# A change to a kernel

A Trainium2 kernel in raw Bass. Each change is traced through the code before it is run; then its result is given, and at the end why.

## The inputs

From the reference program:

~~~python
kernel_name = 'mk_prb_d1_jaxref_r4_e641d0'
_drawn_inputs = setup_inputs
def setup_inputs(seed: int=0):
    np.random.seed(seed)
    _w = jnp.asarray
    def _L0_attn_setup():
        import jax, jax.numpy as jnp
        import numpy as np
        B, S, H, NH = (1, 1024, 256, 16)
        DH = H // NH
        def _split_heads(x):
            b, s, h = x.shape
            return jnp.transpose(x.reshape(b, s, NH, DH), (0, 2, 1, 3))
        key = jax.random.key(seed)
        ks = jax.random.split(key, 9)
        sc = 0.02
        return {'queries': jax.random.normal(ks[0], (B, S, H), jnp.float32), 'keys': jax.random.normal(ks[1], (B, S, H), jnp.float32), 'values': jax.random.normal(ks[2], (B, S, H), jnp.float32), 'Wq_w': jax.random.normal(ks[3], (H, H), jnp.float32) * sc, 'Wq_b': jax.random.normal(ks[4], (H,), jnp.float32) * sc, 'Wk_w': jax.random.normal(ks[5], (H, H), jnp.float32) * sc, 'Wk_b': jax.random.normal(ks[6], (H,), jnp.float32) * sc, 'Wv_w': jax.random.normal(ks[7], (H, H), jnp.float32) * sc, 'Wv_b': jax.random.normal(ks[8], (H,), jnp.float32) * sc}
    _L0_attn_in = _L0_attn_setup()
    def _L0_ffn_setup():
        import jax, jax.numpy as jnp
        import numpy as np
        MAX_VAL = 100.0
        key = jax.random.key(seed)
        k1, k2, k3 = jax.random.split(key, 3)
        B, S, D_IN, D_OUT = (4, 2048, 256, 256)
        x = jax.random.normal(k1, (B, S, D_IN), dtype=jnp.float32)
        weights = jax.random.normal(k2, (D_OUT, D_IN), dtype=jnp.float32)
        scale = jnp.ones((D_OUT,), dtype=jnp.float32)
        bias = jax.random.normal(k3, (D_OUT,), dtype=jnp.float32)
        return {'x': x, 'weights': weights, 'scale': scale, 'bias': bias}
    _L0_ffn_in = _L0_ffn_setup()
    _d = {'L0_attn_queries': _L0_attn_in['queries'], 'L0_attn_keys': _L0_attn_in['keys'], 'L0_attn_values': _L0_attn_in['values'], 'L0_attn_Wq_w': _L0_attn_in['Wq_w'], 'L0_attn_Wq_b': _L0_attn_in['Wq_b'], 'L0_attn_Wk_w': _L0_attn_in['Wk_w'], 'L0_attn_Wk_b': _L0_attn_in['Wk_b'], 'L0_attn_Wv_w': _L0_attn_in['Wv_w'], 'L0_attn_Wv_b': _L0_attn_in['Wv_b'], 'L0_ffn_weights': _L0_ffn_in['weights'], 'L0_ffn_scale': _L0_ffn_in['scale'], 'L0_ffn_bias': _L0_ffn_in['bias']}
    _x0 = _d['L0_attn_queries']
    _d['L0_attn_queries'] = jax.random.normal(jax.random.fold_in(jax.random.key(seed), 1), (16, 1024, 256), dtype=_x0.dtype)
    del _x0
    return _d
def setup_inputs(seed=0):
    import zlib
    import numpy as np
    out = dict(_drawn_inputs(seed))
    spreads = {'L0_ffn_scale': (1.0, 0.2)}
    factors = {'L0_attn_keys': 8.0,
     'L0_attn_values': 8.0,
     'L0_attn_Wq_w': 8.0,
     'L0_attn_Wq_b': 8.0,
     'L0_attn_Wk_w': 8.0,
     'L0_attn_Wk_b': 55.889,
     'L0_attn_Wv_w': 8.0,
     'L0_attn_Wv_b': 64.0}
    for name, (base, spread) in spreads.items():
        noise = np.random.default_rng([zlib.crc32(name.encode()), seed]).standard_normal(out[name].shape)
        drawn = base * np.exp(spread * noise) if base else spread * noise
        out[name] = jnp.asarray(drawn.astype(out[name].dtype))
    for name, factor in factors.items():
        out[name] = (out[name] * factor).astype(out[name].dtype)
    return out
~~~

## The kernel

This version passes the check below. Parts that the changes do not touch are left out, as marked.

~~~python
from contextlib import ExitStack
import concourse.bass as bass
from concourse import mybir
FP32 = mybir.dt.float32
BF16 = mybir.dt.bfloat16
FP32R = mybir.dt.float32r
ALU = mybir.AluOpType
ACT = mybir.ActivationFunctionType
AX = mybir.AxisListType
def attention_block(nc: bass.Bass, x, keys_t, values_t, wq_t, bq, wk_t, bk, wv_t, bv, wf_t, scale, bias, out):
    P = 128
    NB, S, H = x.shape
    T = keys_t.shape[1]
    NH = 16
    DH = H // NH
    EPS = 1e-5
    LIMIT = 100.0
    BANK = 512
    IC = H // P
    HALF = NH // 2
    GROUP = 4
    J = H * 4 // S * 4
    NST = S // P
    NTH = T // BANK
    NTC = T // P
    NA = S // BANK
    TERMS = (0, 0, 1)
    KTERMS = (0, 1, 0)
    KS = len(TERMS) * DH
    MROWS = 3
    KM = KS + MROWS
    SIDES = 2
    SIDE = P // SIDES
    PAIRS = HALF // SIDES
# ... lines 35 to 40 stand in the diff
    with ctx:
        def sb(name, shape, dt):
            return ctx.enter_context(nc.sbuf_tensor(name, shape, dt))
        def sem(name):
            return ctx.enter_context(nc.semaphore(name))
        recip_dram = nc.dram_tensor("recip", (HALF, S), FP32, kind="Internal").ap()
        kstack = sb("kstack", [P, NH // SIDES, T], FP32R)
        qstack = [sb(f"qstack{i}", [P, PAIRS, S], FP32R) for i in range(2)]
        kstack_f = kstack[:, :, :].bitcast(FP32)
        qstack_f = [q[:, :, :].bitcast(FP32) for q in qstack]
        vones = sb("vones", [P, NTC, NH, DH, 2], FP32)
        probs = sb("probs", [P, 2 * GROUP, 2 * BANK], FP32)
# ... lines 53 to 62 stand in the diff
        taken = sb("taken", [P, 2, BANK], FP32)
        fin = sb("fin", [P, 2, S], FP32)
        wq_sb = sb("wq_sb", [P, IC, H], FP32)
        wf_sb = sb("wf_sb", [P, IC, H], FP32)
        bias_parts = sb("bias_parts", [3, H], BF16)
        bias_ones = sb("bias_ones", [3, P], BF16)
        sums = sb("sums", [HALF * S // P, P], FP32)
        ident = sb("ident", [P, P], FP32)
# ... lines 71 to 77 left out
        rstd = sb("rstd", [P, NA, J], FP32)
        shift = sb("shift", [P, NA, J], FP32)
# ... lines 80 to 99 left out
        score_ps = [ctx.enter_context(nc.psum_tensor(f"score_ps{i}", [P, 2 * BANK], FP32)) for i in range(2)]
        value_ps = ctx.enter_context(nc.psum_tensor("value_ps", [P, BANK], FP32))
        RING = 3
        ring = [ctx.enter_context(nc.psum_tensor(f"ring{i}", [P, BANK], FP32)) for i in range(RING)]
# ... lines 104 to 112 left out
        s_ks = sem("s_ks")
# ... lines 114 to 122 left out
        s_stats = sem("s_stats")
        s_mv = sem("s_mv")
        s_rc = sem("s_rc")
        s_rstd = sem("s_rstd")
        s_xn = sem("s_xn")
        s_xT = sem("s_xT")
        s_xTc = sem("s_xTc")
        s_q = sem("s_q")
        s_qr = sem("s_qr")
        s_qc = sem("s_qc")
        s_split = sem("s_split")
# ... lines 134 to 139 stand in the diff
        s_mm = sem("s_mm")
        s_mx = sem("s_mx")
        s_mc = sem("s_mc")
        s_ms = sem("s_ms")
        s_mT = sem("s_mT")
        s_mrow = sem("s_mrow")
        s_rows = [sem(f"s_rows{i}") for i in range(2)]
        s_scores = sem("s_scores")
        s_probs = sem("s_probs")
# ... lines 149 to 158 left out
        def wait(eng, s, value):
            if not (isinstance(value, int) and value <= 0):
                eng.wait_ge(s, value)
        def quad_of(q):
            return q // (NA * NTC // 2), q // (NTC // 2) % NA, q % (NTC // 2)
        def unit_of(u):
            g, a, tp = quad_of(u // GROUP)
# ... lines 166 to 220 stand in the diff
            def load_x(b):
                sp.dma_start(xin[:, :, :, :], x[b].rearrange("(a p j) c -> p a j c", p=P, j=J)).then_inc(s_xin, 16)
            def stack_keys(oc):
                for side in range(SIDES):
                    for r, term in enumerate(KTERMS):
                        row = side * SIDE + r * DH
                        sp.dma_start(kstack_f[row:row + DH, oc * PAIRS:(oc + 1) * PAIRS, :],
                                     key_parts[term][side * SIDE:(side + 1) * SIDE, oc, :]).then_inc(s_kd, 16)
            def fixed(value):
                return value if isinstance(value, int) else sp.to_reg(value)
# ... lines 231 to 240 left out
            def load_queries(b, hh, g):
                for side in range(SIDES):
                    for pair in (2 * g, 2 * g + 1):
                        for r, term in enumerate(TERMS):
                            row = side * SIDE + r * DH
                            sp.dma_start(qstack_f[hh][row:row + DH, pair, :],
                                         parts[side * SIDE + pair:(side + 1) * SIDE:PAIRS, term, hh, :]
                                         ).then_inc(s_load[hh][g], 16)
            def gather(b, hh, a):
                before, now = fixed((b * 2 + hh) * 16), fixed(b * 8 + hh * 4 + a + 1)
                if a == 0:
                    wait(sp, s_out, before)
                sp.wait_ge(s_taken, now)
                g = a // NA
                for side in range(SIDES):
                    row = side * SIDE + g * 2 * DH
                    sp.dma_start(fin[row:row + 2 * DH, :, (a % NA) * BANK:(a % NA + 1) * BANK],
                                 taken[side * SIDE:(side + 1) * SIDE, a % 2, :]).then_inc(s_gather[a % 2], 16)
# ... lines 259 to 265 left out
            sp.dma_start(wq_sb[:, :, :], wq_t.rearrange("(c p) o -> p c o", p=P)).then_inc(s_wq, 16)
# ... lines 267 to 272 left out
            sp.wait_ge(s_ks, NA)
            sp.wait_ge(s_ones, 3)
            for oc in range(2):
                stack_keys(oc)
# ... lines 277 to 290 stand in the diff
                    spread_reciprocals(*last)
                    fb, fh = last
# ... lines 293 to 341 stand in the diff
                    pe.wait_ge(s_probs, b * 2 * UNITS + hh * UNITS + GROUP * (q + 1))
                    if tp == 0:
                        wait(pe, s_taken, b * 8 + hh * 4 + q // 4)
                for h4 in range(GROUP):
                    side, j = h4 // 2, h4 % 2
                    mm = pe.matmul(value_ps[h4 * 32:(h4 + 1) * 32, :],
                                   vones[:, 2 * tp + c, hh * HALF + side * PAIRS + 2 * g + j, :, :],
                                   probs[:, q % 2 * GROUP + c * 2 + j, side * BANK:(side + 1) * BANK],
                                   start=(tp == 0 and c == 0), stop=(tp == NTC // 2 - 1 and c == 1))
                if c == 1:
                    mm.then_inc(s_pv, 1)
            def maxima(b, hh, n, to):
                where = place(b, hh, n)
                if where is None:
                    assert to == len(users) % RING
                    users.append(users[-RING])
                    return
                nb, nh, side, pair, st, th = where
                if n % (TILES // 2) == 0:
                    pe.wait_ge(s_load[nh][pair // 2], nb * LOADS + LOADS)
                rows = slice(side * SIDE, side * SIDE + KS)
                ps = bank(b, to, s_mx, 2 * TILES, hh * TILES + n + 1)
                pe.matmul(ps[:, :], qstack[nh][rows, pair, st * P:(st + 1) * P],
                          kstack[rows, nh * PAIRS + pair, th * BANK:(th + 1) * BANK],
                          start=True, stop=True).then_inc(s_mm, 1)
            def turn_maxima(b, hh, to):
                ps = bank(b, to, s_mrow, 2, hh + 1)
                pe.wait_ge(s_ms, b * 2 + hh + 1)
                rows = ps[0:MROWS * HALF, :].bitcast(BF16)
                for st in range(NST):
                    mm = pe.transpose(rows[:, st * P:(st + 1) * P], mparts[:, st, :, :, :], identb[:, :])
# ... lines 373 to 398 stand in the diff
            for n, (a, oc, to) in enumerate(KEY_JOBS):
                ps = bank(-1, to, s_kr, 0, n + 1)
                for ic in range(IC):
                    mm = pe.matmul(ps[:, :], wk_sb[:, ic, oc * P:(oc + 1) * P],
                                   keys_sb[:, ic, a * BANK:(a + 1) * BANK],
                                   start=(ic == 0), stop=(ic == IC - 1))
                mm.then_inc(s_kp, 1)
            pe.wait_ge(s_id, 6)
            pe.wait_ge(s_wf, 48)
# ... lines 408 to 419 stand in the diff
                for i in range(2):
                    tc = 2 * n + i
                    dst = ps[:, i * H:(i + 1) * H]
                    pe.matmul(dst, ones_row, bv_row, start=True, stop=False)
                    for ic in range(IC):
                        mm = pe.matmul(dst, vals_sb[:, ic, tc * P:(tc + 1) * P], wv_sb[:, ic, :],
                                       start=False, stop=(ic == IC - 1))
                mm.then_inc(s_vp, 1)
# ... lines 428 to 518 stand in the diff
            def reduce_bank(b, hh, n, src):
                where = place(b, hh, n)
                if where is None:
                    return
                side, pair, st, th = where[2:]
                h = side * PAIRS + pair
                dve.wait_ge(s_mm, b * 2 * TILES + hh * TILES + n + 1)
                nc.vector.tensor_reduce(mx[:, st, h, th:th + 1], ring[src][:, :], AX.X, ALU.max).then_inc(s_mx, 1)
            def split_maxima(b, hh):
                step = b * 8 + hh * 4
                dve.wait_ge(s_mx, b * 2 * TILES + (hh + 1) * TILES)
                nc.vector.tensor_reduce(mneg[:, :, :], mx[:, :, :, :], AX.X, ALU.max, negate=True).then_inc(s_mc, 1)
                whole, rest = (m[:, :, :].rearrange("p t (s i) -> p t s i", s=SIDES) for m in (mneg, mrest))
                term = [mparts[:, :, :, k, :] for k in range(MROWS)]
                wait(dve, s_mT, b * 2 + hh)
                dve.wait_ge(s_mc, step + 1)
                nc.vector.tensor_copy(term[0], whole).then_inc(s_mc, 1)
                dve.wait_ge(s_mc, step + 2)
                nc.vector.tensor_tensor(rest, whole, term[0], ALU.subtract).then_inc(s_mc, 1)
                dve.wait_ge(s_mc, step + 3)
                nc.vector.tensor_copy(term[1], rest).then_inc(s_mc, 1)
                dve.wait_ge(s_mc, step + 4)
                nc.vector.tensor_tensor(term[2], rest, term[1], ALU.subtract).then_inc(s_ms, 1)
            def statistics(b, a, j):
                if (a, j) == (0, 0):
                    dve.wait_ge(s_xin, (b + 1) * 16 + 16)
# ... lines 545 to 565 stand in the diff
            def split_keys(a):
                high, low = (part[:, :, a * BANK:(a + 1) * BANK] for part in key_parts_r)
                dve.wait_ge(s_kr, 2 * a + 2)
                nc.vector.tensor_copy(high, key_proj[a]).then_inc(s_kc, 1)
                dve.wait_ge(s_kc, a + 1)
                nc.vector.tensor_tensor(low, key_proj[a], key_parts[0][:, :, a * BANK:(a + 1) * BANK],
                                        ALU.subtract).then_inc(s_ks, 1)
            nc.vector.memset(bias_ones[:, :], 1.0).then_inc(s_ones, 1)
            nc.vector.memset(kstack_f[:, 0:PAIRS, :], 1.0).then_inc(s_ones, 1)
            ROW_TILES = [(a, j) for a in range(NA) for j in range(J)]
            for a, j in ROW_TILES:
                statistics(-1, a, j)
            dve.wait_ge(s_stats, len(ROW_TILES))
# ... lines 579 to 581 left out
            nc.vector.tensor_scalar(sign_sb, wft_sb, 0.0, 2.0, ALU.is_ge, ALU.mult).then_inc(s_sg, 1)
# ... lines 583 to 587 left out
            nc.vector.tensor_copy(parts_bf[1], bias_row).then_inc(s_bs, 1)
            dve.wait_ge(s_bs, 3)
            nc.vector.tensor_tensor(parts_bf[2], bias_row, parts_bf[1], ALU.subtract).then_inc(s_bs, 1)
# ... lines 591 to 598 stand in the diff
                ins = nc.vector.tensor_tensor(wf_sb[:, ic, :], scale_ps, sign_sb[:, ic, :], ALU.mult)
            ins.then_inc(s_ws, 1)
# ... lines 601 to 633 stand in the diff
            def tt(dst, in0, in1, op):
                return nc.gpsimd.tensor_tensor(dst, in0, in1, op)
            ones_block = C_ONE.broadcast_to([P, 2 * BANK]).rearrange("p (o s) -> p o s", o=2)
            def root(b, a):
                step = (b + 1) * 16 + a * 8
                small = [c.broadcast_to([P, J]) for c in (C_EPS, C_MHALF, C_3HALF, C_MONE)]
# ... lines 640 to 642 left out
                tt(varp[:, :], meanvar[:, a, :, 1], eps, ALU.add).then_inc(s_rc, 1)
                pool.wait_ge(s_rc, step + 1)
                tt(r, varp[:, :], mhalf, ALU.pow).then_inc(s_rc, 1)
                pool.wait_ge(s_rc, step + 2)
                tt(newton[:, :], r, r, ALU.mult).then_inc(s_rc, 1)
                pool.wait_ge(s_rc, step + 3)
                tt(newton[:, :], newton[:, :], varp[:, :], ALU.mult).then_inc(s_rc, 1)
                pool.wait_ge(s_rc, step + 4)
                tt(newton[:, :], newton[:, :], mhalf, ALU.mult).then_inc(s_rc, 1)
                pool.wait_ge(s_rc, step + 5)
                tt(newton[:, :], newton[:, :], threehalf, ALU.add).then_inc(s_rc, 1)
                pool.wait_ge(s_rc, step + 6)
                tt(r, r, newton[:, :], ALU.mult).then_inc(s_rc, 1)
                pool.wait_ge(s_rc, step + 7)
# ... lines 657 to 662 stand in the diff
                        for g in range(2):
                            wait(pool, s_load[hh][g], (b + 1) * LOADS)
                cols = slice(a * BANK, (a + 1) * BANK)
                pool.wait_ge(s_qr, (b + 1) * 4 + a * 2 + 2)
                tt(parts_r[:, 0, :, cols], proj[:, :, :], ones_block, ALU.mult).then_inc(s_qc, 1)
                pool.wait_ge(s_qc, (b + 1) * 2 + a + 1)
                tt(parts_r[:, 1, :, cols], proj[:, :, :], parts[:, 0, :, cols], ALU.subtract).then_inc(s_split, 1)
            def base(b):
# ... lines 671 to 683 stand in the diff
                pool.wait_ge(s_spread, (b * 2 + hh + 1) * 16)
                tt(fin[:, 0, :], fin[:, 0, :], fin[:, 1, :], ALU.mult).then_inc(s_norm, 1)
                pool.wait_ge(s_norm, b * 2 + hh + 1)
                pool.wait_ge(s_bcopy, b * 16 + 16)
                tt(fin[:, 1, :].rearrange("p (a q j) -> p a q j", a=NA, j=J),
                   base_cur[:, hh, :].rearrange("p (a q j) -> p a q j", a=NA, j=J),
                   fin[:, 0, :].rearrange("p (a j q) -> p a q j", a=NA, j=J), ALU.add).then_inc(s_res, 1)
            nc.gpsimd.memset(kstack_f[:, PAIRS:, :], 1.0).then_inc(s_ones, 1)
            for i, value in enumerate((EPS, -0.5, 1.5, -1.0, 1.0)):
                ins = nc.gpsimd.memset(const[:, i:i + 1], value)
            ins.then_inc(s_id, 1)
            nc.gpsimd.memset(ident[:, :], 0.0).then_inc(s_id, 1)
# ... lines 696 to 698 left out
            for m in (ident, identb):
                nc.gpsimd.affine_select(out=m[:, :], in_=m[:, :], compare_op=ALU.not_equal, fill=1.0, base=0,
                                        pattern=[[-1, P]], channel_multiplier=1).then_inc(s_id, 1)
# ... lines 702 to 717 stand in the diff
def kernel(**inputs):
    import numpy as np
# ... lines 720 to 744 left out
~~~

## The check

Each version is built for the chip and then run in the instruction-level simulator with its race detector on. The run must end, and the outputs must be finite and agree with the reference within bounds. A version can fail by a data race, a semaphore race, a deadlock, NaN or inf, wrong values, a read of memory that it has not written, or a refusal by the build. The simulator fills memory that was never written with NaN and refuses most reads of bytes that still belong to an earlier tile. The race detector takes semaphore waits and drains, with what follows from them, as order. Queue order serves between TensorE's matmuls and transposes, except in the row-tile case below; on another engine it does not order a compute instruction's write after an earlier compute instruction's read, whatever the distance. It also counts as data races, when nothing orders them, two engines on one PSUM bank and 32-partition quadrant, reads included; two matmuls from different row tiles of one tiling mode into one bank and quadrant; and two Pool instructions in which different Q7 cores both read or both write the same 16 partitions, the cores being counted from each operand's start partition. A wait on an engine's compute instruction covers its earlier compute instructions. Most reads of SBUF or PSUM bytes last written under another tensor's name are refused, padding included.

## Change 1, to the kernel above

~~~diff
--- before.py
+++ after.py
@@ -35,6 +35,7 @@
     LOADS = SIDES * 2 * len(TERMS) * 16
     QUADS = HALF // GROUP * NA * (NTC // 2)
     UNITS = QUADS * GROUP
+    DUOS = UNITS // 2
     TILES = HALF * NST * NTH
     EXP_SCALE = float(DH) ** -0.5
     ctx = ExitStack()
@@ -53,10 +54,10 @@
         parts = sb("parts", [P, 2, 2, S], FP32)
         parts_r = parts[:, :, :, :].bitcast(FP32R)
         proj = sb("proj", [P, 2, BANK], FP32)
-        mrows = proj[0:MROWS * HALF, :, :].rearrange("p o s -> p (o s)")
+        mrows = sb("mrows", [MROWS * HALF, S], FP32)
         xin = sb("xin", [P, NA, J, H], FP32)
         xn = sb("xn", [P, NA, J, H], FP32)
-        xnT = sb("xnT", [P, IC, BANK], FP32)
+        xnT = sb("xnT", [P, NA, IC, BANK], FP32)
         dense = sb("dense", [P, NA, 2, BANK], FP32)
         base_new = sb("base_new", [P, NA, J * H], FP32)
         base_cur = sb("base_cur", [P, NA, J * H], FP32)
@@ -134,6 +135,8 @@
         s_load = [[sem(f"s_load{i}{g}") for g in range(2)] for i in range(2)]
         s_f = sem("s_f")
         s_dense = sem("s_dense")
+        s_clip = sem("s_clip")
+        s_nrm = sem("s_nrm")
         s_base = sem("s_base")
         s_badd = sem("s_badd")
         s_bcopy = sem("s_bcopy")
@@ -166,55 +169,42 @@
             return 2 * g + u % 2, a, 2 * tp + u % GROUP // 2
         def ring_order(jobs, first):
             return [(*job, (first + n) % RING) for n, job in enumerate(jobs)]
-        AHEAD = [(kind, a, i) for a in range(NA) for kind in ("turn", "project", "dense") for i in range(2)]
-        AHEAD_UNITS = [18 + i * 3 for i in range(len(AHEAD))]
-        AHEAD_TIME = {"turn": 0.25, "project": 0.95, "dense": 1.1}
-        LEAD = 12
-        ROWS_UNIT = 60
+        AHEAD = ([("turn", a, 0) for a in range(NA)] + [("project", a, i) for a in range(NA) for i in range(2)]
+                 + [("dense", a, i) for a in range(NA) for i in range(2)])
+        AHEAD_DUOS = [1, 3, 5, 7, 10, 12, 15, 18, 21, 24]
+        LEAD = 48
+        ROWS_DUO = 22
+        RECIP_UNIT = 14
         KEY_JOBS = ring_order([(n // 2, n % 2) for n in range(2 * NTH)], 0)
         SCALE_BANK = len(KEY_JOBS) % RING
-        FIRST_JOBS = ring_order(AHEAD, len(KEY_JOBS) + 1)
-        VALUE_JOBS = ring_order([(n,) for n in range(NTC // 2)], len(KEY_JOBS) + 1 + len(AHEAD))
-        assert (len(KEY_JOBS) + 1 + len(VALUE_JOBS)) % RING == 0 and len(AHEAD) % RING == 0 and LEAD % RING == 0
-        def ring_jobs(ahead):
-            weight = [1.0] * UNITS
-            if ahead:
-                weight[:20] = [0.75] * 20
-                for job, i in zip(AHEAD, AHEAD_UNITS):
-                    weight[i] += AHEAD_TIME[job[0]]
-            steps, n, order = [], LEAD, 0
-            for i in range(UNITS):
-                upto = LEAD + round(TILES * sum(weight[:i + 1]) / sum(weight))
-                jobs = [("max", k, 0) for k in range(n, upto)]
-                n = upto
-                if ahead:
-                    jobs += [job for job, at in zip(AHEAD, AHEAD_UNITS) if at == i]
-                if i == ROWS_UNIT:
-                    jobs.append(("rows", 0, 0))
-                steps.append([(*job, (order + k) % RING) for k, job in enumerate(jobs)])
-                order += len(jobs)
-            assert n == TILES + LEAD and order % RING == 0
-            return steps
-        LAST_BANK = [next(i for i, jobs in enumerate(ring_jobs(ahead)) if ("max", TILES - 1) in [j[:2] for j in jobs])
-                     for ahead in (False, True)]
-        assert max(LAST_BANK) < ROWS_UNIT
+        VALUE_JOBS = ring_order([(n,) for n in range(NTC // 2)], len(KEY_JOBS) + 1)
+        assert (len(KEY_JOBS) + 1 + len(VALUE_JOBS)) % RING == 0 and LEAD % RING == 0
+        assert (TILES + 1) % RING == 0 and (len(AHEAD) + UNITS) % 2 == 0 and TILES == 4 * DUOS
+        assert (TILES - LEAD) // 4 < ROWS_DUO
+        def duo_maxima(d):
+            return [(LEAD + 4 * d + k, (4 * d + k + (d > ROWS_DUO)) % RING) for k in range(4)]
+        ROWS_BANK = 4 * (ROWS_DUO + 1) % RING
+        def duo_job(d):
+            return (AHEAD[AHEAD_DUOS.index(d)], AHEAD_DUOS.index(d)) if d in AHEAD_DUOS else (None, None)
+        def score_tile(u, ahead):
+            return (u + (sum(d < u // 2 for d in AHEAD_DUOS) if ahead else 0)) % 2
         def place(b, hh, n):
             if n >= TILES:
                 if hh == 1 and isinstance(b, int) and b == NB - 1:
                     return None
                 b, hh, n = (b, 1, n - TILES) if hh == 0 else (b + 1, 0, n - TILES)
-            pair, st, th, side = n // (SIDES * NST * NTH), n // (SIDES * NTH) % NST, n // SIDES % NTH, 1 - n % SIDES
+            pair, st, th, side = n // (SIDES * NST * NTH), n // (SIDES * NTH) % NST, n // SIDES % NTH, n % SIDES
             return b, hh, side, pair, st, th
         def run(eng, half_step):
-            half_step(0, 0, None, None, False)
-            half_step(0, 1, (0, 0), None, True)
+            half_step(0, 0, True, None, None, True, False)
+            half_step(0, 1, True, (0, 0), None, False, True)
             with eng.Fori(1, NB - 1) as b:
-                half_step(b, 0, (b - 1, 1), (b - 1, 0), False)
-                half_step(b, 1, (b, 0), (b - 1, 1), True)
-            half_step(NB - 1, 0, (NB - 2, 1), (NB - 2, 0), False)
-            half_step(NB - 1, 1, (NB - 1, 0), (NB - 2, 1), False)
-            half_step(None, None, (NB - 1, 1), (NB - 1, 0), False)
-            half_step(None, None, None, (NB - 1, 1), False)
+                half_step(b, 0, True, (b - 1, 1), (b - 1, 0), True, False)
+                half_step(b, 1, True, (b, 0), (b - 1, 1), False, True)
+            half_step(NB - 1, 0, True, (NB - 2, 1), (NB - 2, 0), False, False)
+            half_step(NB - 1, 1, True, (NB - 1, 0), (NB - 2, 1), False, False)
+            half_step(NB, 0, False, (NB - 1, 1), (NB - 1, 0), False, False)
+            half_step(NB, 1, False, None, (NB - 1, 1), False, False)
         block = ctx.enter_context(nc.Block())
         @block.sync
         def _(sp):
@@ -277,14 +267,18 @@
             sp.wait_ge(s_split, NA)
             load_queries(0, 0, 0)
             sp.wait_ge(s_kd, 2 * SIDES * len(KTERMS) * 16)
-            def half_step(b, hh, att, last, ahead):
+            def scored(b, hh, units):
+                now = fixed((b * 2 + hh) * UNITS + units)
+                sp.wait_ge(s_scores, now)
+            def half_step(b, hh, now, att, last, prep, ahead):
+                if now:
+                    if last:
+                        scored(*last, UNITS)
+                    load_queries(b, hh, 1)
                 if last:
                     gather(*last, 3)
-                if b is not None:
-                    load_queries(b, hh, 1)
-                if last:
                     pack_sums(*last)
-                if b is not None and hh == 0 and not (isinstance(b, int) and b == NB - 1):
+                if prep:
                     sp.wait_ge(s_badd, b * 4 + 4)
                     load_x(b + 1)
                 if last:
@@ -293,49 +287,60 @@
                     result = out[fb].rearrange("(f p j) c -> f p (j c)", f=2, p=P)[fh]
                     sp.wait_ge(s_res, fb * 2 + fh + 1)
                     sp.dma_start(result, fin[:, 1, :]).then_inc(s_out, 16)
-                if b is not None and hh == 1:
+                if now and hh == 1:
                     sp.wait_ge(s_badd, b * 4 + 4)
                     sp.dma_start(base_cur[:, :, :], base_new[:, :, :]).then_inc(s_bcopy, 16)
                 if att:
                     gather(*att, 0)
-                    gather(*att, 1)
-                if b is not None and hh == 0:
+                if now and hh == 0:
+                    if att:
+                        scored(*att, UNITS // 2)
                     load_queries(b, 1, 0)
                 if ahead:
                     sp.wait_ge(s_split, b * NA + 2 * NA)
+                    scored(*att, UNITS // 2)
                     load_queries(b + 1, 0, 0)
                 if att:
-                    gather(*att, 2)
-                if b is not None:
+                    gather(*att, 1)
+                if now:
                     sp.wait_ge(s_mrow, b * 2 + hh + 1)
                     for side in range(SIDES):
                         sp.dma_start(qstack_f[hh][side * SIDE + KS:side * SIDE + KM, :, :],
                                      mrows[side * MROWS * PAIRS:(side + 1) * MROWS * PAIRS, :]
                                      ).then_inc(s_rows[hh], 16)
+                if att:
+                    gather(*att, 2)
             run(sp, half_step)
             sp.wait_ge(s_out, NB * 2 * 16)
         @block.tensor
         def _(pe):
-            users = []
+            users, tile_users = [], []
             def bank(b, n, s, per, k, shift=0):
                 if len(users) >= RING:
                     s0, per0, k0, shift0 = users[-RING]
-                    pe.wait_ge(s0, (b + shift0) * per0 + k0)
+                    wait(pe, s0, (b + shift0) * per0 + k0)
                 assert n == len(users) % RING
                 users.append((s, per, k, shift))
                 return ring[n]
-            def scores(b, hh, u, side):
+            def tile(b, n, s, per, k, shift=0):
+                if len(tile_users) >= 2:
+                    s0, per0, k0, shift0 = tile_users[-2]
+                    wait(pe, s0, (b + shift0) * per0 + k0)
+                assert n == len(tile_users) % 2
+                tile_users.append((s, per, k, shift))
+                return score_ps[n]
+            def scores(b, hh, att, u, to):
                 pair, a, tc = unit_of(u)
-                if side == 0:
-                    if u == 0:
-                        pe.wait_ge(s_rows[hh], b * 32 + 32)
-                    wait(pe, s_probs, b * 2 * UNITS + hh * UNITS + u - 1)
-                rows = slice(side * SIDE, side * SIDE + KM)
-                mm = pe.matmul(score_ps[u % 2][:, side * BANK:(side + 1) * BANK],
-                               kstack[rows, hh * PAIRS + pair, tc * P:(tc + 1) * P],
-                               qstack[hh][rows, pair, a * BANK:(a + 1) * BANK], start=True, stop=True)
-                if side == 1:
-                    mm.then_inc(s_scores, 1)
+                ab, ah = att
+                if u == 0:
+                    pe.wait_ge(s_rows[ah], ab * 32 + 32)
+                ps = tile(b, to, s_probs, 2 * UNITS, (hh - 1) * UNITS + u + 1)
+                for side in range(SIDES):
+                    rows = slice(side * SIDE, side * SIDE + KM)
+                    mm = pe.matmul(ps[:, side * BANK:(side + 1) * BANK],
+                                   kstack[rows, ah * PAIRS + pair, tc * P:(tc + 1) * P],
+                                   qstack[ah][rows, pair, a * BANK:(a + 1) * BANK], start=True, stop=True)
+                mm.then_inc(s_scores, 1)
             def weigh(b, hh, q, c):
                 g, a, tp = quad_of(q)
                 if c == 0:
@@ -373,26 +378,28 @@
                 mm.then_inc(s_mT, 1)
             def next_batch(b, kind, a, i, to):
                 if kind == "turn":
-                    ps = bank(b, to, s_xTc, 4, a * 2 + i + 1, 1)
+                    ps = tile(b, to, s_xTc, 2, a + 1, 1)
                     pe.wait_ge(s_xn, (b + 1) * NA + a + 1)
-                    for j in range(J):
-                        mm = pe.transpose(ps[:, j * P:(j + 1) * P], xn[:, a, j, i * P:(i + 1) * P], ident[:, :])
+                    for ic in range(IC):
+                        for j in range(J):
+                            mm = pe.transpose(ps[:, ic * BANK + j * P:ic * BANK + (j + 1) * P],
+                                              xn[:, a, j, ic * P:(ic + 1) * P], ident[:, :])
                     mm.then_inc(s_xT, 1)
                 elif kind == "project":
-                    ps = bank(b, to, s_qr, 4, a * 2 + i + 1, 1)
-                    pe.wait_ge(s_xTc, (b + 1) * 4 + a * 2 + 2)
+                    ps = tile(b, to, s_qr, 4, a * 2 + i + 1, 1)
+                    pe.wait_ge(s_xTc, (b + 1) * NA + a + 1)
                     for ic in range(IC):
-                        mm = pe.matmul(ps[:, :], wq_sb[:, ic, i * P:(i + 1) * P], xnT[:, ic, :],
+                        mm = pe.matmul(ps[:, 0:BANK], wq_sb[:, ic, i * P:(i + 1) * P], xnT[:, a, ic, :],
                                        start=(ic == 0), stop=(ic == IC - 1))
                     mm.then_inc(s_q, 1)
                 else:
-                    ps = bank(b, to, s_dense, 4, a * 2 + i + 1, 1)
+                    ps = tile(b, to, s_dense, 4, a * 2 + i + 1, 1)
                     for j in range(2):
                         dst = ps[:, j * H:(j + 1) * H]
                         pe.matmul(dst, bias_ones[:, :], bias_parts[:, :], start=True, stop=False)
                         for ic in range(IC):
                             col = (i * 2 + j) * P
-                            mm = pe.matmul(dst, xnT[:, ic, col:col + P], wf_sb[:, ic, :],
+                            mm = pe.matmul(dst, xnT[:, a, ic, col:col + P], wf_sb[:, ic, :],
                                            start=False, stop=(ic == IC - 1))
                     mm.then_inc(s_f, 1)
             pe.wait_ge(s_wk, 48)
@@ -408,12 +415,12 @@
             ps = bank(-1, SCALE_BANK, s_ws, 0, 1)
             pe.matmul(ps[:, 0:H], ones_row, scale_row, start=True, stop=True).then_inc(s_sc, 1)
             pe.wait_ge(s_wq, 32)
-            for job in FIRST_JOBS:
-                if job[:3] == ("dense", 0, 0):
+            for n, job in enumerate(AHEAD):
+                if job == ("dense", 0, 0):
                     pe.wait_ge(s_bd, 16)
                     pe.wait_ge(s_ones, 3)
                     pe.wait_ge(s_ws, 1)
-                next_batch(-1, *job)
+                next_batch(-1, *job, n % 2)
             pe.wait_ge(s_wv, 48)
             for n, to in VALUE_JOBS:
                 ps = bank(-1, to, s_vr, 0, n + 1)
@@ -428,91 +435,94 @@
             pe.wait_ge(s_kd, 2 * SIDES * len(KTERMS) * 16)
             for n in range(LEAD):
                 maxima(-1, 1, TILES + n, n % RING)
-            def half_step(b, hh, att, last, ahead):
-                if b is not None and hh == 0:
+            def half_step(b, hh, now, att, last, prep, ahead):
+                if hh == 0:
                     users[-RING:] = [(s, per, k, shift - 1) for s, per, k, shift in users[-RING:]]
-                steps = ring_jobs(ahead)
-                for i in range(UNITS):
-                    q, u = i // GROUP, i % GROUP
-                    jobs = steps[i] if b is not None else []
-                    def ring_work(some):
-                        for kind, a, k, to in some:
-                            if kind == "max":
-                                maxima(b, hh, a, to)
-                            elif kind == "rows":
-                                turn_maxima(b, hh, to)
-                            else:
-                                next_batch(b, kind, a, k, to)
+                    tile_users[-2:] = [(s, per, k, shift - 1) for s, per, k, shift in tile_users[-2:]]
+                for d in range(DUOS):
+                    most = duo_maxima(d)
                     if att:
-                        scores(*att, i, 0)
-                    ring_work(jobs[0:1])
-                    if att:
-                        scores(*att, i, 1)
-                    ring_work(jobs[1:2])
-                    if u % 2 and (last if q == 0 else att):
-                        weigh(*(last if q == 0 else att), (q - 1) % QUADS, u // 2)
-                    ring_work(jobs[2:])
+                        for u in (2 * d, 2 * d + 1):
+                            scores(b, hh, att, u, score_tile(u, ahead))
+                    if now:
+                        for n, to in most[:2]:
+                            maxima(b, hh, n, to)
+                    if last if d < 2 else att:
+                        weigh(*(last if d < 2 else att), (d // 2 - 1) % QUADS, d % 2)
+                    if now:
+                        for n, to in most[2:]:
+                            maxima(b, hh, n, to)
+                        if d == ROWS_DUO:
+                            turn_maxima(b, hh, ROWS_BANK)
+                    job, n = duo_job(d)
+                    if ahead and job:
+                        next_batch(b, *job, (2 * d + 2 + n) % 2)
             run(pe, half_step)
         @block.scalar
         def _(act):
-            def exponentials(b, hh, u):
+            def exponentials(b, hh, u, src):
                 q = u // GROUP
                 if u % GROUP == 0:
                     wait(act, s_pv, b * 2 * QUADS + hh * QUADS + q - 1)
                 act.wait_ge(s_scores, b * 2 * UNITS + hh * UNITS + u + 1)
-                nc.scalar.activation(probs[:, q % 2 * GROUP + u % GROUP, :], score_ps[u % 2][:, :],
+                nc.scalar.activation(probs[:, q % 2 * GROUP + u % GROUP, :], score_ps[src][:, :],
                                      ACT.Exp, scale=EXP_SCALE).then_inc(s_probs, 1)
             def take(b, hh, a):
                 wait(act, s_gather[a % 2], (b * 4 + hh * 2 + a // 2) * 32)
                 act.wait_ge(s_pv, b * 2 * QUADS + hh * QUADS + 4 * a + 4)
                 nc.scalar.activation(taken[:, a % 2, :], value_ps[:, :], ACT.Copy).then_inc(s_taken, 1)
-            def take_job(b, hh, ahead, kind, a, i, src):
+            def take_rows(b, hh):
+                act.wait_ge(s_mT, b * 2 + hh + 1)
+                wait(act, s_rows[1 - hh], (b + hh) * 32)
+                nc.scalar.activation(mrows[:, :], ring[ROWS_BANK][0:MROWS * HALF, :].bitcast(BF16),
+                                     ACT.Copy).then_inc(s_mrow, 1)
+            def take_job(b, kind, a, i, src):
                 if kind == "turn":
-                    if i == 0:
-                        wait(act, s_f, (b + 1) * 4 + a * 2)
-                    act.wait_ge(s_xT, (b + 1) * 4 + a * 2 + i + 1)
-                    nc.scalar.activation(xnT[:, i, :], ring[src][:, :], ACT.Copy).then_inc(s_xTc, 1)
-                if kind == "project":
+                    wait(act, s_f, (b + 1) * 4)
+                    act.wait_ge(s_xT, (b + 1) * NA + a + 1)
+                    nc.scalar.activation(xnT[:, a, :, :], score_ps[src][:, :].rearrange("p (c s) -> p c s", c=IC),
+                                         ACT.Copy).then_inc(s_xTc, 1)
+                elif kind == "project":
                     if i == 0:
                         wait(act, s_split, (b + 1) * NA + a)
-                        if a == 0:
-                            wait(act, s_rows[0], (b + 1) * 32)
-                            wait(act, s_rows[1], b * 32)
                     act.wait_ge(s_q, (b + 1) * 4 + a * 2 + i + 1)
-                    nc.scalar.activation(proj[:, i, :], ring[src][:, :], ACT.Relu,
+                    nc.scalar.activation(proj[:, i, :], score_ps[src][:, 0:BANK], ACT.Relu,
                                          bias=bq_sb[:, i:i + 1]).then_inc(s_qr, 1)
-                if kind == "rows":
-                    act.wait_ge(s_mT, b * 2 + hh + 1)
-                    wait(act, s_split, (b + 2 if ahead else b + 1) * NA)
-                    wait(act, s_rows[1 - hh], (b + hh) * 32)
-                    nc.scalar.activation(mrows, ring[src][0:MROWS * HALF, :].bitcast(BF16),
-                                         ACT.Copy).then_inc(s_mrow, 1)
+                else:
+                    if a == 0 and i == 0:
+                        wait(act, s_badd, (b + 1) * 4)
+                    act.wait_ge(s_f, (b + 1) * 4 + a * 2 + i + 1)
+                    nc.scalar.activation(dense[:, a, i, :], score_ps[src][:, 0:BANK], ACT.Copy).then_inc(s_dense, 1)
             act.wait_ge(s_wk, 48)
             for n, (a, oc, src) in enumerate(KEY_JOBS):
                 act.wait_ge(s_kp, n + 1)
                 nc.scalar.activation(key_proj[a][:, oc, :], ring[src][:, :], ACT.Relu,
                                      bias=bk_sb[:, oc:oc + 1]).then_inc(s_kr, 1)
             act.wait_ge(s_wq, 32)
-            for kind, a, i, src in FIRST_JOBS:
-                take_job(-1, 1, True, kind, a, i, src)
+            for n, job in enumerate(AHEAD):
+                if job == ("dense", 0, 0):
+                    act.wait_ge(s_ks, NTH)
+                take_job(-1, *job, n % 2)
             act.wait_ge(s_id, 6)
             for n, src in VALUE_JOBS:
                 act.wait_ge(s_vp, n + 1)
                 nc.scalar.activation(vones[:, 2 * n:2 * n + 2, :, :, 0],
                                      ring[src][:, :].rearrange("p (i h d) -> p i h d", i=2, d=DH),
                                      ACT.Relu).then_inc(s_vr, 1)
-            def half_step(b, hh, att, last, ahead):
-                steps = ring_jobs(ahead)
-                for i in range(UNITS):
+            def half_step(b, hh, now, att, last, prep, ahead):
+                for d in range(DUOS):
                     if att:
-                        exponentials(*att, i)
-                    if b is not None:
-                        for kind, a, k, src in steps[i]:
-                            take_job(b, hh, ahead, kind, a, k, src)
-                    if last and i == GROUP - 1:
+                        for u in (2 * d, 2 * d + 1):
+                            exponentials(*att, u, score_tile(u, ahead))
+                    if last and d == 1:
                         take(*last, 3)
-                    if att and i % (4 * GROUP) == GROUP - 1 and i > GROUP:
-                        take(*att, i // (4 * GROUP) - 1)
+                    if att and d % 8 == 1 and d > 1:
+                        take(*att, d // 8 - 1)
+                    if now and d == ROWS_DUO:
+                        take_rows(b, hh)
+                    job, n = duo_job(d)
+                    if ahead and job:
+                        take_job(b, *job, (2 * d + 2 + n) % 2)
             run(act, half_step)
         @block.vector
         def _(dve):
@@ -545,21 +555,6 @@
                 nc.vector.bn_stats(stats[:, a, j, :], xin[:, a, j, :]).then_inc(s_stats, 1)
             def aggregate(a, j):
                 nc.vector.bn_aggr(meanvar[:, a, j, :], stats[:, a, j, :]).then_inc(s_mv, 1)
-            def normalise(b, a, j):
-                if (a, j) == (0, 0):
-                    wait(dve, s_base, (b + 1) * NA)
-                if j == 0:
-                    dve.wait_ge(s_rstd, (b + 1) * NA + a + 1)
-                ins = nc.vector.tensor_scalar(xn[:, a, j, :], xin[:, a, j, :], rstd[:, a, j:j + 1],
-                                              shift[:, a, j:j + 1], ALU.mult, ALU.add)
-                if j == J - 1:
-                    ins.then_inc(s_xn, 1)
-            def clip(b, a, i, src):
-                if a == 0 and i == 0:
-                    wait(dve, s_badd, (b + 1) * 4)
-                dve.wait_ge(s_f, (b + 1) * 4 + a * 2 + i + 1)
-                nc.vector.tensor_scalar(dense[:, a, i, :], ring[src][:, :], LIMIT, -LIMIT,
-                                        ALU.min, ALU.max).then_inc(s_dense, 1)
             def reciprocals(b, hh):
                 dve.wait_ge(s_pack, (b * 2 + hh + 1) * 16)
                 nc.vector.reciprocal(sums[:, :], sums[:, :]).then_inc(s_rec, 1)
@@ -591,8 +586,6 @@
             dve.wait_ge(s_sg, 1)
             nc.vector.tensor_scalar(sign_sb, sign_sb, 1.0, None, ALU.subtract).then_inc(s_sg, 1)
             dve.wait_ge(s_sg, 2)
-            for a, j in ROW_TILES:
-                normalise(-1, a, j)
             dve.wait_ge(s_sc, 1)
             scale_ps = ring[SCALE_BANK][:, 0:H]
             for ic in range(IC):
@@ -601,33 +594,24 @@
             for a in range(NTH):
                 split_keys(a)
             dve.wait_ge(s_ks, NTH)
-            for kind, a, i, src in FIRST_JOBS:
-                if kind == "dense":
-                    clip(-1, a, i, src)
             for n in range(LEAD):
                 reduce_bank(-1, 1, TILES + n, n % RING)
-            def half_step(b, hh, att, last, ahead):
-                steps = ring_jobs(ahead)
-                for i in range(UNITS):
-                    q, u = i // GROUP, i % GROUP
-                    if ahead and i < 8:
-                        statistics(b, *ROW_TILES[i])
-                    if ahead and i in (5, 9):
-                        dve.wait_ge(s_stats, (b + 1) * 8 + i - 1)
-                    if b is not None:
-                        for kind, a, k, src in steps[i]:
-                            if kind == "max":
-                                reduce_bank(b, hh, a, src)
-                                if a == TILES - 1:
-                                    split_maxima(b, hh)
-                            if kind == "dense":
-                                clip(b, a, k, src)
-                    if ahead and 5 <= i < 13:
-                        aggregate(*ROW_TILES[i - 5])
-                    if ahead and 12 <= i < 20:
-                        normalise(b, *ROW_TILES[i - 12])
-                    if last and q == 2 and u == 1:
+            def half_step(b, hh, now, att, last, prep, ahead):
+                for d in range(DUOS):
+                    if prep and d == 17:
+                        dve.wait_ge(s_stats, (b + 2) * 8)
+                    if now:
+                        for n, src in duo_maxima(d):
+                            reduce_bank(b, hh, n, src)
+                            if n == TILES - 1:
+                                split_maxima(b, hh)
+                    if last and d == RECIP_UNIT // 2:
                         reciprocals(*last)
+                    if prep and 9 <= d < 17:
+                        statistics(b, *ROW_TILES[d - 9])
+                    if prep and 17 <= d < 21:
+                        for a, j in ROW_TILES[2 * (d - 17):2 * (d - 17) + 2]:
+                            aggregate(a, j)
             run(dve, half_step)
         @block.gpsimd
         def _(pool):
@@ -657,6 +641,18 @@
                 tt(m, meanvar[:, a, :, 0], mone, ALU.mult).then_inc(s_rc, 1)
                 pool.wait_ge(s_rc, step + 8)
                 tt(m, m, r, ALU.mult).then_inc(s_rstd, 1)
+            def normalise(b, a):
+                if a == 0:
+                    wait(pool, s_base, (b + 1) * NA)
+                    wait(pool, s_xT, (b + 1) * NA)
+                pool.wait_ge(s_rstd, (b + 1) * NA + a + 1)
+                tt(xn[:, a, 0, :], xin[:, a, 0, :], rstd[:, a, 0:1].broadcast_to([P, H]), ALU.mult).then_inc(s_nrm, 1)
+                pool.wait_ge(s_nrm, (b + 1) * NA + a + 1)
+                tt(xn[:, a, 0, :], xn[:, a, 0, :], shift[:, a, 0:1].broadcast_to([P, H]), ALU.add)
+                for j in range(1, J):
+                    ins = nc.gpsimd.tensor_scalar(xn[:, a, j, :], xin[:, a, j, :], rstd[:, a, j:j + 1],
+                                                  shift[:, a, j:j + 1], ALU.mult, ALU.add)
+                ins.then_inc(s_xn, 1)
             def split_queries(b, a):
                 if a == 0:
                     for hh in range(2):
@@ -671,13 +667,17 @@
                 wait(pool, s_bcopy, (b + 1) * 16)
                 for a in range(NA):
                     pool.wait_ge(s_xn, (b + 1) * NA + a + 1)
+                    pool.wait_ge(s_dense, (b + 1) * 4 + 2 * a + 1)
                     tt(base_new[:, a, :], xin[:, a, :, :].rearrange("p j c -> p (j c)"),
                        xn[:, a, :, :].rearrange("p j c -> p (j c)"), ALU.add).then_inc(s_base, 1)
-                for a in range(NA):
                     for i in range(2):
+                        k = (b + 1) * 4 + a * 2 + i + 1
+                        nc.gpsimd.tensor_scalar(dense[:, a, i, :], dense[:, a, i, :], LIMIT, -LIMIT,
+                                                ALU.min, ALU.max).then_inc(s_clip, 1)
                         if i == 0:
                             pool.wait_ge(s_base, (b + 1) * NA + a + 1)
-                        pool.wait_ge(s_dense, (b + 1) * 4 + a * 2 + i + 1)
+                            pool.wait_ge(s_dense, k + 1)
+                        pool.wait_ge(s_clip, k)
                         part = base_new[:, a, i * BANK:(i + 1) * BANK]
                         tt(part, part, dense[:, a, i, :], ALU.add).then_inc(s_badd, 1)
             def finish(b, hh):
@@ -702,16 +702,21 @@
             for a in range(NA):
                 root(-1, a)
             for a in range(NA):
+                normalise(-1, a)
+            for a in range(NA):
                 split_queries(-1, a)
             base(-1)
-            def half_step(b, hh, att, last, ahead):
+            def half_step(b, hh, now, att, last, prep, ahead):
                 if ahead:
-                    root(b, 0)
-                    root(b, 1)
+                    split_queries(b, 0)
                 if last:
                     finish(*last)
+                if prep:
+                    for a in range(NA):
+                        root(b, a)
+                    for a in range(NA):
+                        normalise(b, a)
                 if ahead:
-                    split_queries(b, 0)
                     split_queries(b, 1)
                     base(b)
             run(pool, half_step)
~~~

### Trace

1. Hunks in order.
 - Constants: DUOS=32.
 - SBUF: `mrows` becomes its own tensor, `xnT` doubles. New semaphores `s_clip`, `s_nrm`.
 - Schedule: AHEAD has 10 jobs on `AHEAD_DUOS`, LEAD=48, ROWS_DUO=22; `side = n % SIDES`.
 - Sync: `scored` waits, gathers and query loads move.
 - PE: `tile` allocates `score_ps`; next-batch jobs leave `ring`; order goes by duo.
 - ACT: `take_rows`, and dense copied unclipped.
 - DVE: `normalise` and `clip` removed, statistics moved.
 - Pool: `normalise`, clip in `base`, root moved to the `prep` half.

2. Sizes: S=T=1024, J=4, NA=NTH=2, TILES=128, UNITS=64, QUADS=16. Asserts: 4+1+4=9 and 48 divide by 3; 129 divides by 3; 10+64 is even; 128=4*32; (128-48)//4=20<22. All hold.

3. Space. Printed large tensors: kstack 32768, qstack 32768, vones 16384, probs 32768, parts 16384, proj 4096, mrows 4096; xin, xn, xnT, dense, base_new, base_cur, fin 8192 each = 57344; taken 4096, wq/wf 4096, bias 768, sums and ident 1024. The sum is 206592 bytes against about 212992 usable. Some 6400 remain for the unprinted tensors. Where their sizes follow (mx 512, mneg and mrest 256 each, mparts 384, identb 256, stats 192) they are small. The prologue inputs' placement is not printed, so the total is incomplete, but nothing printed exceeds the limit.

4. Ring order. Before the first half there are 9+48=57 users, so bank 0 is next. Duo 0 uses banks 0,1,2,0; duo 22 ends after 92 maxima, and rows take bank 92%3=2. Duo 23 starts at 93%3=0, as `(d > ROWS_DUO)` gives. A half has 129 users, so the next starts at 0. In the final half with maxima `place` returns None from n=128, and PE and DVE both skip.

5. Tile order. Prologue jobs use n%2, ten of them. With `ahead`, unit 4 (duo 2) follows one job: `score_tile`=(4+1)%2=1, and the job after duo 1 is at (2+2+0)%2=0. The last job, duo 24, n=9, is (50+9)%2=1; unit 50 is (50+10)%2=0. Does the Fori reuse hold? At hh=0 both lists shift by -1. For hh=0 the score entry is `(hh - 1) * UNITS + u + 1`: b*128-64+u+1, which is (b-1,1,u). In half (0,1) the first two tiles wait on `s_dense` 3 and 4, the prologue jobs. The counts match.

6. PE against ACT progress. Duo 2 weighs q=0, needing `s_probs` for units 0..3, scored in duos 0 and 1. ACT exponential q waits for q-2, weighed by duo 2q-1. Duo 9 finishes q=3 and ACT takes it at d=9; PE q=4 at duo 10 waits `s_taken`. `take(last, 3)` at d=1 follows the last weigh, also duo 1. No cycle here.

7. Bank conflicts and row tiles. Score sides 0 and 1 use distinct 2 KiB banks. Reuse waits for ACT (`s_probs`, `s_xTc`, `s_qr` or `s_dense`), so a full-array job after a row-tiled one is ordered. Ring banks alternate side over three slots, but in the half-steps each reuse waits `s_mx` or `s_mrow`. The two dense groups in a bank are sequential, so the second `start=True` clears bits only after the first sum is complete, which the Trainium skill's PSUM page permits for finished data.

8. Query loads. `load_queries(b,hh,1)` overwrites pairs 2,3 last scored for (b-1,hh), which is `last`: `scored(*last, UNITS)` closes it. `load_queries(b,1,0)` overwrites pairs 0,1 read by att=(b-1,1); g=0 is q<8, units 0..31, and `scored(*att, UNITS // 2)` covers them. The load of (b+1,0,0) does the same with att=(b,0). Maxima reads precede those scores, and the TensorE page says matmuls complete in program order. Row writes 48..50 come after `scored(*last, UNITS)`.

9. Can sync stall the next maxima? Tile n=128 falls at duo 20. In hh=0 with `att` its load stands right behind a wait for 32 scored units. In hh=1 it needs `s_split` b*2+4: Pool splits 0 and 1 need project jobs at duos 5,7 and 10,12. Split 0 also needs `s_load[1][1]`, issued at the start of that half. Project a=1 waits for split 0, which precedes `finish`. Sync's `s_res` needs that finish, whose reciprocal is at DVE d=7, fed by the take at d=1. No edge leads back from d=20.

10. Rows. n=127 is at duo 19, then `split_maxima`; PE turns rows at duo 22 and ACT takes them at duo 22. For `mrows` reuse, hh=0 waits `s_rows[1]` b*32 and hh=1 waits `s_rows[0]` (b+1)*32, each the previous reader. The next half's u=0 waits `s_rows`; its DMA stands before `gather(*att, 2)`. Closed.

11. Statistics. Load b+1 waits `s_badd` b*4+4, after all xin readers on Pool. At d=9..16 eight statistics bring `s_stats` to (b+2)*8, awaited at d=17; at b=0 this is 16. The removed DVE wait on `s_rstd` used to protect `meanvar`: does aggregate now race the old root? DVE's wait on `s_xin` follows the load, which follows `s_badd` from `base(b-1)`, later on Pool than the root. Closed. `stats` reuse follows the same chain if root waits on aggregation, in unprinted lines 640-642.

12. Pool normalise. Waits at b: `s_base` (b+1)*2 and `s_xT` (b+1)*2; turns now raise `s_xT` twice per batch, so both old readers of xn are done. `s_rstd` closes rstd and shift, though the writer is Pool too. The in-place add waits `s_nrm` (b+1)*2+a+1. The other rows are disjoint, and every operand starts at partition 0. The next root overwrites rstd only after `base` waited `s_xn`. The SBUF operands are reachable by GpSimd.

13. xnT: turn waits `s_f` (b+1)*4, covering all four dense jobs and the earlier projects. Project waits `s_xTc` (b+1)*2+a+1, one increment per a. The copy is [P,2,512] on both sides.

14. Clip. For a=0,i=0, k=(b+1)*4+1 and `s_dense` k is already awaited. Then k+1 is awaited before the i=1 clip. `s_clip` k equals the clips issued. ACT rewrites dense after `s_badd` (b+1)*4. Clipping from SBUF keeps the value, and `s_base` precedes both adds.

15. Prologue aliases. ACT's new `s_ks` wait protects key data before dense; DVE reaches `split_keys` after `s_sc`, already issued by PE, so no cycle. `base` now waits `s_dense` before base_new, restoring an order through DVE. Whether wft_sb or another prologue input lies in xn, now written by Pool without DVE's sign step ahead, is in left-out lines; this remains open.

16. Weighing. No printed access or count fails. The riskiest new access is Pool's overwrite of xn one half early; `wait(pool, s_xT, (b + 1) * NA)` with the `s_base` wait closes it. The residue is the unprinted prologue aliases, root's wait on aggregation and the space margin. The forecast is a pass.

Verdict before the run: it passes the check (chance of passing: 84 in 100).

### Result

The version passed the check. It also gave the right result on a Trainium2 chip.

## Why change 1 passed

A near version deadlocked:

~~~text
DeadlockException: Deadlock detected!
simulate(): machine quiescent with 23 timeline(s) still parked — deadlock:
  core 0 I-529: parked on SemWait { wait: SyncWait { sync_type: semaphore, id: 125, ant_name: Some("s_xTc"), wait_mode: sem_ge_imm, wait_value: Some(2), wait_reg: None }, receive_overhead_ns: 12 }
  core 0 I-5308: parked on SemWait { wait: SyncWait { sync_type: semaphore, id: 134, ant_name: Some("s_f"), wait_mode: sem_ge_imm, wait_value: Some(2), wait_reg: None }, receive_overhead_ns: 4 }
[cut]
~~~

From that version to this one (the hunks that bear on the fault; 5 others are left out):

~~~diff
--- before.py
+++ after.py
@@ -478,5 +479,5 @@
             def take_job(b, kind, a, i, src):
                 if kind == "turn":
-                    wait(act, s_f, (b + 1) * 4 + a * 2)
+                    wait(act, s_f, (b + 1) * 4)
                     act.wait_ge(s_xT, (b + 1) * NA + a + 1)
                     nc.scalar.activation(xnT[:, a, :, :], score_ps[src][:, :].rearrange("p (c s) -> p c s", c=IC),
~~~

The change reorders `AHEAD` so both turns and all four projects precede any dense job. In the passing version ACT's turn waits on `wait(act, s_f, (b + 1) * 4)`. In the prologue b is -1, so that value is 0 and no wait is emitted. In later batches it asks only for the previous batch's four dense jobs, which have already been issued on TensorE. That also protects `xnT` from being overwritten before its readers finish.

The near version adds `a * 2`. For turn a=1 in the prologue this asks for `s_f` >= 2, which the message prints on I-5308, likely ACT. Only dense jobs raise `s_f`. TensorE, in program order, must first issue project (0,1). That job takes `score_ps[1]` again and waits for the turn a=1 copy, `s_xTc` >= 2, printed on I-529, likely TensorE. Each waits for the other. The rule comes from the code's counts, and the message confirms it. An offset per a fitted the old order, where dense a=0 came before turn a=1. Now `xnT` has its own half per a and needs none.

The near version's five other differing hunks are not printed here, and nothing in this message is tied to them. Their effect alone is not run.

The trace in hindsight. The forecast was right. Step 13 reached the deciding line, but only as protection of `xnT` ("turn waits `s_f` (b+1)*4"). It did not ask whether the wait can be met before the dense jobs, and steps 5, 6 and 9 did not trace the prologue handshake between turn and project either. At b=-1 the value is 0, so it can. Steps 3, 11 and 15 left doubts on unprinted lines: total space, root's wait on aggregation, and prologue aliases in `xn`. The result settles that the build found space and that the simulator met no race or bad read there. The right result on the chip is a separate observation.

To carry over. When a change reorders jobs shared by two engines, recompute each cross-engine wait for the first pass and check that the increments it asks for can come without the job it holds up.
